# A change to a kernel

A Trainium2 kernel in Tile for eight cores. Each change is traced through the code before it is run; then its result is given, and at the end why.

## The inputs

From the reference program:

~~~python
kernel_name = 'mk_macaron_d1_jaxref_r8_82418e'
~~~

The reference program's inputs, by name, type and shape, before any split over the cores:

~~~text
L0_attn_u: bfloat16 [1, 2048, 256]
L0_attn_W_in: bfloat16 [1160, 256]
L0_attn_conv_w: bfloat16 [640, 4]
L0_attn_conv_b: bfloat16 [640]
L0_attn_dt_bias: bfloat16 [8]
L0_attn_A_log: bfloat16 [8]
L0_attn_D_param: bfloat16 [8]
L0_attn_norm_w: bfloat16 [512]
L0_attn_W_out: bfloat16 [256, 512]
L0_ffn_W_q: bfloat16 [256, 128]
L0_ffn_keys: bfloat16 [2, 64, 64]
L0_ffn_down_embed: bfloat16 [512, 256]
L0_ffn_up_embed: bfloat16 [512, 256]
L0_ffn_gate_w: bfloat16 [256, 1024]
L0_ffn_up_w: bfloat16 [256, 1024]
L0_ffn_down_w: bfloat16 [1024, 256]
~~~

## The kernel

This version passes the check below. Parts that the changes do not touch are left out, as marked.

~~~python
import ml_dtypes
import numpy as np
from concourse import mybir
import concourse.bass as bass
from concourse.libnrt import (
    PhysicalAddress,
    get_dma_mask_from_physical,
    logical_to_physical_core_id,
)
BF = mybir.dt.bfloat16
F32 = mybir.dt.float32
ACT = mybir.ActivationFunctionType
ALU = mybir.AluOpType
ENG = mybir.EngineType
GROUPS = [list(range(8))]
NEG = -1.0e30
def input_shard_spec():
    return {}
def _mask_table():
    tab = np.zeros((8, 16), np.float32)
    for c in range(8):
        tab[c, 0:c] = 1.0
        tab[c, 8 + c : 16] = 1.0
    return tab
def _const_table():
    t = np.zeros((128, 416), np.float32)
    i = np.arange(128)
    t[:, 0:128] = np.eye(128)
    t[:, 128:256] = i[:, None] <= i[None, :]
    t[:, 256:384] = np.where(i[:, None] <= i[None, :], 0.0, NEG)
    for b in range(3):
        for k in range(16):
            t[32 * b + k, 384 + k] = 1.0
            t[32 * b + k, 400 + k] = -1.0
    return t.astype(ml_dtypes.bfloat16)
class K:
    def __init__(self, tc, ins, out, sb, pp):
        self.tc, self.nc, self.ins, self.out = tc, tc.nc, ins, out
        self.sb, self.pp = sb, pp
    def ps(self, name, dtype=F32):
        return self.pp.tile([128, 512 if dtype == F32 else 1024], dtype, tag="ps", name=name)
    def warm(self, n):
        for _ in range(n):
            self.nc.tensor.matmul(self.wps[:], self.zero[:, 0:128], self.zero[:], start=True, stop=True)
    def t(self, shape, dtype, name):
        return self.sb.tile(list(shape), dtype, name=name)
    def load(self):
        nc, ins, t = self.nc, self.ins, self.t
# ... lines 49 to 53 left out
        self.cwn = t([128, 5, 4], BF, "cwn")
        self.x = t([128, 2, 256], BF, "x")
        self.xq = t([128, 2, 256], BF, "xq")
        self.keys = t([128, 64], BF, "keys")
        self.wq = t([128, 2, 128], BF, "wq")
        self.gw = [t([128, 2, 512], BF, f"gw{i}") for i in range(2)]
        self.uw = [t([128, 2, 512], BF, f"uw{i}") for i in range(2)]
# ... lines 61 to 64 left out
        self.woT = t([128, 4, 256], BF, "woT")
        self.wdn = t([8, 256], BF, "wdn")
        self.nw = t([128, 4], BF, "nw")
        self.cb = t([1, 640], BF, "cb")
        self.dtb = t([1, 8], BF, "dtb")
        self.alog = t([128, 8], BF, "alog")
        self.dpar = t([128, 8], BF, "dpar")
        self.mtab = t([128, 16], F32, "mtab")
        a, s, g = nc.scalar, nc.sync, nc.gpsimd
        pid = s.partition_id()
        s.dma_start(out=self.x[:], in_=u[bass.ds(pid * 256, 256), :].rearrange("(t p) d -> p t d", p=128))
        s.dma_start(out=self.xq[:], in_=u.rearrange("(s r) d -> r s d", s=2)[bass.ds(pid * 128, 128), :, :])
        a.dma_start(out=self.cA[:], in_=ca[:, :])
        a.dma_start(out=self.cwn[:], in_=ins["L0_attn_conv_w"].rearrange("(b p) k -> p b k", p=128))
        a.dma_start(out=self.wq[:], in_=ins["L0_ffn_W_q"].rearrange("(k p) j -> p k j", p=128))
        a.dma_start(out=self.keys[:], in_=ins["L0_ffn_keys"].rearrange("t d k -> (t d) k"))
        a.dma_start(out=self.wcn[:], in_=win[512:1152, :].rearrange("(b p) d -> p b d", p=128))
        cols = lambda name, i: ins[name][:, i * 512 : (i + 1) * 512].rearrange("(k p) j -> p k j", p=128)
        for i in range(2):
            s.dma_start(out=self.gw[i][:], in_=cols("L0_ffn_gate_w", i))
# ... lines 85 to 97 left out
        self.ident = self.cA[:, 0:128]
# ... lines 99 to 101 left out
    def late_loads(self):
        nc, ins, g = self.nc, self.ins, self.nc.gpsimd
        g.dma_start(out=self.nw[:], in_=ins["L0_attn_norm_w"].rearrange("(k p) -> p k", p=128))
        g.dma_start(out=self.dpar[:], in_=ins["L0_attn_D_param"][:].unsqueeze(0).broadcast_to((128, 8)))
        tab = nc.inline_tensor(_mask_table(), name="mtab_d")
        pid = g.partition_id()
        g.dma_start(out=self.mtab[:], in_=tab[bass.ds(pid, 1), :].broadcast_to((128, 16)))
    def diag(self, eng, b):
        for tap in range(4):
            eng.tensor_scalar(self.dg[b][:, tap, :], self.ident, self.cwf[:, b, tap : tap + 1], None, ALU.mult)
    def wconv_mm(self, b, k):
        p = self.ps("wc")
        self.nc.tensor.matmul(p[:], self.wcn[:, b, k * 128 : (k + 1) * 128], self.dg[b][:].rearrange("p a c -> p (a c)"), start=True, stop=True)
        return p
    def wconv_ev(self, b, k, p, eng):
        eng(self.wconv[:, k, :, b * 128 : (b + 1) * 128], p[:].rearrange("p (a c) -> p a c", a=4))
    def wconv_piece(self, b, k, eng=None):
        self.wconv_ev(b, k, self.wconv_mm(b, k), eng or self.nc.scalar.copy)
    def stats(self, src, st, mv, i):
        self.nc.vector.bn_stats(st[:, i, :], src)
        self.nc.vector.bn_aggr(mv[:, i, :], st[:, i, :])
    def rstd(self, dst, src, scale=1.0):
        a = self.nc.scalar
        a.activation(dst, src, ACT.Ln, scale=scale, bias=self.eps[:])
        a.activation(dst, dst, ACT.Exp, scale=-0.5)
    def norm(self, src, mv, rs, xn, i):
        self.nc.vector.tensor_scalar(xn[:, i, :], src, mv[:, i, 0:1], rs[:, i : i + 1], ALU.subtract, ALU.mult)
    def transpose_tile(self, pv, xn_i, t):
        for k in range(2):
            self.nc.tensor.transpose(pv[:, k, t, :], xn_i[:, k * 128 : (k + 1) * 128], self.ident)
    def gate_mm(self, xT, c2):
        nc = self.nc
        pg, pu = self.ps("pg"), self.ps("pu")
        gv, uv = (p[:].rearrange("p (a l) -> p a l", a=2) for p in (pg, pu))
        for w, v in ((self.gw, gv), (self.uw, uv)):
            for a in range(2):
                ch = c2 * 2 + a
                for k in range(2):
                    nc.tensor.matmul(v[:, a, :], w[ch // 4][:, k, (ch % 4) * 128 : (ch % 4 + 1) * 128], xT[:, k, :], start=k == 0, stop=k == 1)
        return gv, uv
    def gate_act(self, gv, nm):
        sg = self.sb.tile([128, 2, 256], BF, tag=nm + "sg", bufs=4, name="sg")
        self.nc.scalar.activation(sg[:], gv, ACT.Silu)
        return sg
    def gate_mul(self, sg, uv, hT, c2):
        self.nc.vector.tensor_tensor(hT[:, c2 * 2 : c2 * 2 + 2, :], sg[:], uv, ALU.mult)
    def gate_chunk(self, xT, c2, hT, nm):
        gv, uv = self.gate_mm(xT, c2)
        sg = self.gate_act(gv, nm)
        self.gate_mul(sg, uv, hT, c2)
    def dots(self, xT, sd, c2):
        nc = self.nc
        p = self.ps("dots")
        pv = p[:].rearrange("p (a l) -> p a l", a=2)
        for a in range(2):
            ch = c2 * 2 + a
            for k in range(2):
                nc.tensor.matmul(pv[:, a, :], self.deT[:, k, ch * 128 : (ch + 1) * 128], xT[:, k, :], start=k == 0, stop=k == 1)
        nc.scalar.activation(sd[:, c2 * 2 : c2 * 2 + 2, :], pv, ACT.Silu)
    def route_mm(self, qs):
        rp = self.ps("r")
        for e in range(2):
            self.nc.tensor.matmul(rp[:, e * 128 : (e + 1) * 128], qs[:, e, :], self.KB[:], start=True, stop=True)
        return rp
    def route_copy(self, rp, nm):
        R = self.t([128, 2, 2, 64], F32, f"{nm}R")
        self.nc.scalar.copy(R[:].rearrange("p e s k -> p (e s k)"), rp[:, 0:256])
        return R
    def route_a(self, R, nm):
        nc, t, v = self.nc, self.t, self.nc.vector
        m8 = t([128, 2, 2, 8], F32, f"{nm}m8")
        for e in range(2):
            for s in range(2):
                v.max(m8[:, e, s, :], R[:, e, s, :])
        nmx = t([128, 2], F32, f"{nm}nmx")
        v.scalar_tensor_tensor(nmx[:], m8[:, :, 0, 0], -1.0, m8[:, :, 1, 0], ALU.mult, ALU.subtract)
        nb = nmx[:].unsqueeze(2).broadcast_to((128, 2, 8))
        rx = t([128, 2, 8], F32, f"{nm}rx")
        mx = t([128, 2, 8], F32, f"{nm}mx")
        v.tensor_tensor(rx[:], R[:, :, 0, 0:8], nb, ALU.add)
        v.tensor_tensor(mx[:], m8[:, :, 0, :], nb, ALU.add)
        S = t([128, 2, 8, 64], F32, f"{nm}S")
        def s_of(e, eng):
            eng.tensor_tensor(S[:, e], rx[:, e, :].unsqueeze(2).broadcast_to((128, 8, 64)), R[:, e, 1, :].unsqueeze(1).broadcast_to((128, 8, 64)), ALU.add)
        s_of(1, nc.gpsimd)
        cand = t([128, 2, 8, 8], F32, f"{nm}cand")
        v.tensor_tensor(cand[:], mx[:].unsqueeze(3).broadcast_to((128, 2, 8, 8)), m8[:, :, 1, :].unsqueeze(2).broadcast_to((128, 2, 8, 8)), ALU.add)
        top = t([128, 2, 8], F32, f"{nm}top")
        for e in range(2):
            v.max(top[:, e, :], cand[:, e].rearrange("p a b -> p (a b)"))
        s_of(0, v)
        return top, S
    def route_exp(self, r, nm):
        nc, t = self.nc, self.t
        top, S = r
        ex = t([128, 2, 8], F32, f"{nm}ex")
        nc.scalar.activation(ex[:], top[:], ACT.Exp)
        E = t([128, 2, 512], F32, f"{nm}E")
        for e in range(2):
            nc.scalar.activation(E[:, e], S[:, e].rearrange("p a b -> p (a b)"), ACT.Exp)
        return ex, E
    def route_z(self, ex, nm):
        t, v, a = self.t, self.nc.vector, self.nc.scalar
        z = t([128, 2], F32, f"{nm}z")
        v.tensor_reduce(z[:], ex[:], mybir.AxisListType.X, ALU.add)
        rz = t([128, 2], F32, f"{nm}rz")
        v.reciprocal(rz[:], z[:])
        dg = t([128, 2, 128], BF, f"{nm}dg")
        for e in range(2):
            a.activation(dg[:, e], self.ident, ACT.Copy, scale=rz[:, e : e + 1])
        return z, dg
    def route_p(self, r, z, E, nm):
        t, v = self.t, self.nc.vector
        top, S = r
        P = t([128, 2, 512], BF, f"{nm}P")
        acc = t([128, 2], F32, f"{nm}acc")
        for e in range(2):
            Sf = S[:, e].rearrange("p a b -> p (a b)")
            v.scalar_tensor_tensor(P[:, e, 0:511], Sf[:, 0:511], top[:, e, 7:8], E[:, e, 0:511], ALU.is_ge, ALU.mult, accum_out=acc[:, e : e + 1])
            v.tensor_tensor(P[:, e, 511:512], z[:, e : e + 1], acc[:, e : e + 1], ALU.subtract)
        return P
    def apply_mm(self, P, dg):
        p = self.ps("pT")
        pv = p[:].rearrange("p (c l) -> p c l", c=4)
        for ch in range(4):
            self.nc.tensor.matmul(pv[:, ch, :], P[:, ch * 128 : (ch + 1) * 128], dg, start=True, stop=True)
        return pv
    def apply_mul(self, pv, sd, hT, e, tt):
        sl = slice(tt * 64, tt * 64 + 64)
        sdv = sd[:].rearrange("p c (l two) -> p c l two", two=2)
        hv = hT[:, 8:12, :].rearrange("p c (l two) -> p c l two", two=2)
        self.nc.vector.tensor_tensor(hv[:, :, sl, e], sdv[:, :, sl, e], pv[:, :, sl], ALU.mult)
    def ffn_tail(self, hT, sd, r, ex, E, z, dg, nm, fin, mid=None):
        TT = (1, 0)
        po = {tt: self.ps(f"po{tt}") for tt in TT}
        for tt in TT:
            self.down(po[tt], hT, tt, 0, 8)
        P = self.route_p(r, z, E, nm)
        if mid:
            mid()
        pv = [self.apply_mm(P[:, e], dg[:, e]) for e in range(2)]
        self.warm(2)
        for tt in TT:
            for e in range(2):
                self.apply_mul(pv[e], sd, hT, e, tt)
            self.down(po[tt], hT, tt, 8, 12)
        for tt in TT:
            fin(tt, po[tt])
    def down(self, po, hT, t, c0, c1):
        for ch in range(c0, c1):
            w = self.dw[:, ch, :] if ch < 8 else self.ue[:, ch - 8, :]
            self.nc.tensor.matmul(po[:, 0:256], hT[:, ch, t * 128 : (t + 1) * 128], w, start=ch == 0, stop=ch == 11)
    def gather(self, dst, src, **kw):
        tc = self.tc
        with tc.collective(replica_groups=GROUPS, shared_outs=[dst], sems=1) as cc:
            (s,) = cc.sems
            inc = cc.remote_dma_broadcast_einops(dst, src, remote_sem=s, **kw)
            cc.wait_inc(s, inc, acquire=[dst])
    def phys(self, arm, r):
        return logical_to_physical_core_id(arm.logical - arm.logical % 8 + r, arm.node_id_4)
    def send(self, cc, arm, r, dst, src, sem):
        pa = PhysicalAddress.from_phys(self.phys(arm, r), node_id=arm.node_id_4)
        mask = get_dma_mask_from_physical(arm.pa.phys, pa.phys)
        cc.remote_dma(dst, src, remote_sem=sem, pid=pa.pnc, routing_id=pa.rid, dma_engine_mask=mask)
    def incs(self, arm, srcs, r):
        return sum(bin(get_dma_mask_from_physical(self.phys(arm, s), self.phys(arm, r))).count("1") for s in srcs)
    def prep(self):
        nc, t = self.nc, self.t
        v, g, a = nc.vector, nc.gpsimd, nc.scalar
        self.eps = t([128, 1], F32, "eps")
        self.ones_r = t([1, 128], BF, "ones_r")
        self.ones_f = t([128, 128], F32, "ones_f")
        self.upper = t([128, 128], F32, "upper")
        self.KB = t([128, 128], BF, "KB")
        self.c3 = t([96, 128], BF, "c3")
        self.selp = t([96, 2, 4, 2, 64], BF, "selp")
        self.wconv = t([128, 2, 4, 640], BF, "wconv")
        self.wdtT = t([128, 2, 8], BF, "wdtT")
        self.aneg = t([128, 8], F32, "aneg")
        self.cwf = t([128, 5, 4], F32, "cwf")
        self.nwf = t([128, 4], F32, "nwf")
        self.dg = [t([128, 4, 128], BF, f"dgc{b}") for b in range(5)]
        self.H1 = t([128, 9, 6], BF, "H1")
        self.sp = [t([128, 11, 4], F32, f"sp{i}") for i in range(3)]
        self.FIN = t([128, 2, 7, 256], BF, "FIN")
        a.preload_act_table_set("natural_log_exp_and_others")
        self.zero = t([128, 512], BF, "zero")
        self.wps = self.pp.tile([128, 512], F32, tag="warm", bufs=1, name="warm")
        v.memset(self.zero[:], 0.0)
        self.warm(11)
        v.memset(self.c3[:], 0.0)
        v.memset(self.KB[:], 0.0)
        v.memset(self.ones_r[:], 1.0)
        v.memset(self.ones_f[:], 1.0)
        v.memset(self.H1[:, 0, :], 0.0)
        v.memset(self.eps[:], 1e-5)
        for sp in self.sp:
            v.memset(sp[:], 1.0)
    def run(self):
        tc, nc, t = self.tc, self.nc, self.t
        v, g, a, T = nc.vector, nc.gpsimd, nc.scalar, nc.tensor
        TT = (1, 0)
        self.load()
        self.prep()
        v.tensor_copy(self.cwf[:], self.cwn[:])
        self.diag(v, 0)
        self.diag(v, 1)
        for b in (2, 3, 4):
            self.diag(g, b)
        st = t([128, 4, 6], F32, "f1st")
        mv = t([128, 4, 2], F32, "f1mv")
        rs = t([128, 4], F32, "f1rs")
        xn = t([128, 4, 256], BF, "f1xn")
        xT = t([128, 2, 256], BF, "xT1")
        xqT = t([128, 2, 256], BF, "xqT")
        src = [self.x[:, 0, :], self.x[:, 1, :], self.xq[:, 0, :], self.xq[:, 1, :]]
        def feat(i0):
            p = self.ps("tp", BF)
            pv = p[:, 0:512].rearrange("p (k t l) -> p k t l", k=2, t=2)
            for j in range(2):
                self.norm(src[i0 + j], mv, rs, xn, i0 + j)
                self.transpose_tile(pv, xn[:, i0 + j, :], j)
            return p
        for i in (0, 1):
            self.stats(src[i], st, mv, i)
        self.rstd(rs[:, 0:2], mv[:, 0:2, 1])
        for i in (2, 3):
            self.stats(src[i], st, mv, i)
        self.rstd(rs[:, 2:4], mv[:, 2:4, 1])
        a.preload_act_table_set("silu_and_others")
        w00 = self.wconv_mm(0, 0)
        self.warm(5)
        w01 = self.wconv_mm(0, 1)
        fx = feat(0)
        fq = feat(2)
        flat = lambda ap: ap.rearrange("p k l -> p (k l)")
        v.tensor_copy(flat(xT[:]), fx[:, 0:512])
        a.copy(flat(xqT[:]), fq[:, 0:512])
        self.wconv_ev(0, 0, w00, v.tensor_copy)
        hT = t([128, 12, 256], BF, "f1hT")
        sd = t([128, 4, 256], BF, "f1sd")
        gu0 = self.gate_mm(xT, 0)
        v.tensor_copy(self.KB[0:64, 0:64], self.keys[0:64, :])
        v.tensor_copy(self.KB[64:128, 64:128], self.keys[64:128, :])
        self.wconv_ev(0, 1, w01, v.tensor_copy)
        g.tensor_copy(self.upper[:], self.cA[:, 128:256])
        g.tensor_copy(self.selp[:], self.sel.rearrange("p (t j h) -> p t h j", t=2, j=2).unsqueeze(4).broadcast_to((96, 2, 4, 2, 64)))
        sg0 = self.gate_act(gu0[0], "f1")
        qp = self.ps("q")
        for e in range(2):
            for s in range(2):
                for k in range(2):
                    T.matmul(qp[64 * s : 64 * s + 64, e * 128 : (e + 1) * 128], self.wq[:, k, 64 * e : 64 * e + 64], xqT[:, k, s * 128 : (s + 1) * 128], start=k == 0, stop=k == 1)
        qs = t([128, 2, 128], BF, "f1qs")
        a.copy(qs[:].rearrange("p a b -> p (a b)"), qp[:, 0:256])
        self.gate_mul(sg0, gu0[1], hT, 0)
        gu1 = self.gate_mm(xT, 1)
        rp = self.route_mm(qs)
        sg1 = self.gate_act(gu1[0], "f1")
        R = self.route_copy(rp, "f1")
        self.gate_mul(sg1, gu1[1], hT, 1)
        r = self.route_a(R, "f1")
        self.wconv_piece(1, 0)
        self.gate_chunk(xT, 2, hT, "f1")
        self.wconv_piece(1, 1)
        self.gate_chunk(xT, 3, hT, "f1")
        self.wconv_piece(2, 0)
        self.dots(xT, sd, 0)
        self.dots(xT, sd, 1)
        a.preload_act_table_set("natural_log_exp_and_others")
        ex, E = self.route_exp(r, "f1")
        z, dg = self.route_z(ex, "f1")
        a.activation(self.aneg[:], self.alog[:], ACT.Exp)
        self.late_loads()
        g.memset(self.FIN[:], 0.0)
        g.tensor_copy(self.nwf[:], self.nw[:])
        for k in range(4):
            g.tensor_scalar(self.woT[:, k, :], self.woT[:, k, :], self.nwf[:, k : k + 1], None, ALU.mult)
        x1 = t([128, 2, 256], F32, "x1")
        def mid():
            for b, k in ((2, 1), (3, 0), (3, 1), (4, 0), (4, 1)):
                self.wconv_piece(b, k)
            pd_ = self.ps("pwd", BF)
            self.warm(4)
            for k in range(2):
                T.transpose(pd_[:, k * 8 : k * 8 + 8], self.wdn[:, k * 128 : (k + 1) * 128], self.ident[0:8, 0:8])
            v.tensor_copy(self.wdtT[:].rearrange("p k h -> p (k h)"), pd_[:, 0:16])
            v.tensor_scalar(self.aneg[:], self.aneg[:], -1.0, None, ALU.mult)
        lnt = self.ln_alloc("m")
        def fin(tt, po):
            v.scalar_tensor_tensor(x1[:, tt, :], po[:, 0:256], 0.5, self.x[:, tt, :], ALU.mult, ALU.add)
            self.ln_stats(x1, lnt, tt)
        self.ffn_tail(hT, sd, r, ex, E, z, dg, "f1", fin, mid)
        x2, lnt = self.mamba(x1, lnt)
        self.ffn2(x2, lnt)
    def ln_alloc(self, nm):
        t = self.t
        return t([128, 2, 6], F32, nm + "st"), t([128, 2, 2], F32, nm + "mv"), t([128, 2], F32, nm + "rs"), t([128, 2, 256], BF, nm + "xn")
    def ln_stats(self, x, lnt, tt):
        st, mv, rs, xn = lnt
        self.stats(x[:, tt, :], st, mv, tt)
        self.rstd(rs[:, tt : tt + 1], mv[:, tt, 1:2])
    def ln_feat(self, x, lnt, tt):
        st, mv, rs, xn = lnt
        self.norm(x[:, tt, :], mv, rs, xn, tt)
        p = self.ps("tp", BF)
        pv = p[:, 0:256].rearrange("p (k t l) -> p k t l", k=2, t=1)
        self.transpose_tile(pv, xn[:, tt, :], 0)
        return p[:, 0:256].rearrange("p (k l) -> p k l", k=2)
    def mamba(self, x1, lnt):
        tc, nc, t = self.tc, self.nc, self.t
        v, g, a, T = nc.vector, nc.gpsimd, nc.scalar, nc.tensor
        TT = (1, 0)
# ... lines 415 to 425 left out
        def conv_begin(tt):
            px[tt], pb[tt] = self.ps(f"px{tt}"), self.ps(f"pb{tt}")
            T.matmul(px[tt][:], self.ones_r[:], self.cb[:, 0:512], start=True, stop=False)
            T.matmul(pb[tt][:, 0:128], self.ones_r[:], self.cb[:, 512:640], start=True, stop=False)
        def conv(tt, taps):
            for tap in taps:
                for k in range(2):
                    last = tap == 0 and k == 1
                    lw = xm[:, k, 1 + tap + tt * 128 : 129 + tap + tt * 128]
                    T.matmul(px[tt][:], lw, self.wconv[:, k, tap, 0:512], start=False, stop=last)
                    T.matmul(pb[tt][:, 0:128], lw, self.wconv[:, k, tap, 512:640], start=False, stop=last)
        def z_proj(tt):
            pz = self.ps("pz")
            for k in range(2):
                T.matmul(pz[:], xm[:, k, 4 + tt * 128 : 132 + tt * 128], self.wzT[:, k, :], start=k == 0, stop=k == 1)
            return pz
# ... lines 442 to 450 left out
        pz1 = z_proj(1)
        v.tensor_copy(xm[:, :, 4:132], pk)
        self.gather(H1[:, 1:9, :], h1[:].rearrange("p k c -> p (k c)"), repeat="R p f -> S p R f")
        for tt in TT:
            for k in range(2):
                T.matmul(dv[:, tt, :], xm[:, k, 4 + tt * 128 : 132 + tt * 128], self.wdtT[:, k, :], start=k == 0, stop=False)
            T.matmul(dv[:, tt, :], self.ones_r[:], self.dtb[:], start=False, stop=True)
        dt = t([128, 2, 8], F32, "dt")
        a.activation(dt[:], dv, ACT.Softplus)
# ... lines 460 to 462 left out
        pid = v.partition_id()
# ... lines 464 to 476 left out
        r2 = t([16, 128], F32, "r2")
        mid = t([16, 128], BF, "mid")
# ... lines 479 to 489 left out
        ET = t([128, 8, 4], F32, "ET")
# ... lines 491 to 501 left out
        def bc_silu(tt):
            a.activation(bc[:, tt, 0:64], pb[tt][:, 0:64], ACT.Silu)
            a.activation(bc[:, tt, 64:192].rearrange("p (a b) -> p a b", a=2), pb[tt][:, 64:128].unsqueeze(1).broadcast_to((128, 2, 64)), ACT.Silu)
        def bc_T(tt):
            ptb = self.ps("ptb", BF)
            T.transpose(ptb[0:64, 0:128], bc[:, tt, 0:64], self.ident)
            T.transpose(ptb[:, 128:256], bc[:, tt, 64:192], self.ident)
            return ptb
        def bc_copy(tt, ptb):
            v.tensor_copy(bT[:, tt * 128 : (tt + 1) * 128], ptb[0:64, 0:128])
            v.tensor_copy(cT[:, tt * 128 : (tt + 1) * 128], ptb[:, 128:256])
# ... lines 513 to 538 left out
        L = t([128, 2, 8, 128], BF, "L")
        selp = lambda tt, h: self.selp[:, tt, h].rearrange("p a b -> p (a b)")
        cTb = lambda tt: cT[:, tt * 128 : (tt + 1) * 128].unsqueeze(1).broadcast_to((128, 4, 128))
        def e_block(i):
            p = self.ps("pE")
            pv = p[:].rearrange("p (h l) -> p h l", h=4)
            for h in range(4):
                T.matmul(pv[:, h, :], selp(min(i, 1), h), c3[:], start=True, stop=i < 2)
                if i == 2:
                    T.matmul(pv[:, h, :], selp(0, h), c3[:, 127:128].broadcast_to((96, 128)), start=False, stop=True)
            a.activation(ecum[:, i], pv, ACT.Exp)
        def d_block(tt, hh):
            p = self.ps("pD")
            pv = p[:].rearrange("p (h l) -> p h l", h=4)
            o = tt * 8 + hh * 4
            T.matmul(p[:], c3[:], self.nsel[:, o : o + 4].unsqueeze(2).broadcast_to((96, 4, 128)), start=True, stop=False)
            for h in range(4):
                T.matmul(pv[:, h, :], self.sel[:, o + h : o + h + 1].broadcast_to((96, 128)), c3[:], start=False, stop=False)
            T.matmul(p[:], self.ident, self.negm.unsqueeze(1).broadcast_to((128, 4, 128)), start=False, stop=True)
            a.activation(L[:, tt, hh * 4 : hh * 4 + 4, :], pv, ACT.Exp)
        def ce_mul(i):
            v.tensor_tensor(ce[:, i], ecum[:, i], cTb(min(i, 1)), ALU.mult)
        def l_mul(tt):
            v.tensor_tensor(L[:, tt], L[:, tt], cb[:, tt : tt + 1, :].broadcast_to((128, 8, 128)), ALU.mult)
        pys = {}
        def y_diag(tt):
            for j in range(2):
                py = pys[tt, j] = self.ps(f"py{tt}{j}")
                T.matmul(py[:, 0:256], self.ident, xD[:, tt, j * 256 : (j + 1) * 256], start=True, stop=False)
                for h in range(4):
                    hd = 4 * j + h
                    T.matmul(py[:, h * 64 : (h + 1) * 64], L[:, tt, hd, :], xdt[:, tt, hd * 64 : (hd + 1) * 64], start=False, stop=False)
        def y_state(tt, i, s, stop):
            for j in range(2):
                b = j * 64
                for h in range(4):
                    T.matmul(pys[tt, j][:, h * 64 : (h + 1) * 64], ce[b : b + 64, i, h, :], s[b : b + 64, h * 64 : (h + 1) * 64], start=False, stop=stop and h == 3)
# ... lines 576 to 588 left out
        ST = t([128, 8, 256], BF, "ST")
# ... lines 590 to 595 left out
        for tt in TT:
# ... lines 597 to 635 left out
        for tt in TT:
# ... lines 637 to 648 left out
        for tt in TT:
            po = self.ps("pout")
            for c in range(4):
                T.matmul(po[:, 0:256], yT[:, tt, c, :], self.woT[:, c, :], start=c == 0, stop=c == 3)
            v.scalar_tensor_tensor(x2[:, tt, :], po[:, 0:256], rms[:, tt : tt + 1], x1[:, tt, :], ALU.mult, ALU.add)
            self.ln_stats(x2, lnt, tt)
            self.warm(2 * tt)
        a.preload_act_table_set("silu_and_others")
        return x2, lnt
    def ffn2(self, x2, lnt):
        tc, nc, t = self.tc, self.nc, self.t
        v, g, a, T = nc.vector, nc.gpsimd, nc.scalar, nc.tensor
        TT = (1, 0)
        xT = t([128, 2, 256], BF, "xT2")
        self.warm(5)
        for tt in TT:
            pk = self.ln_feat(x2, lnt, tt)
            v.tensor_copy(xT[:, :, tt * 128 : (tt + 1) * 128], pk)
        qp = self.ps("q")
        qv = qp[:].rearrange("p (e l) -> p e l", e=2)
        for e in range(2):
            for d in range(2):
                for k in range(2):
                    T.matmul(qv[64 * d : 64 * d + 64, e, :], self.wq[:, k, 64 * e : 64 * e + 64], xT[:, k, :], start=k == 0, stop=k == 1)
        qd = t([128, 2, 2, 128], BF, "qd")
        for d in range(2):
            (v.tensor_copy if d else a.copy)(qd[:, d], qv[:, :, d * 128 : (d + 1) * 128])
        qs = t([128, 2, 128], BF, "f2qs")
        with tc.collective(replica_groups=GROUPS, shared_outs=[qs[:]], sems=1) as cc:
            (s,) = cc.sems
            for arm in tc.SwitchCoreId([ENG.Pool], n=128):
                rank = arm.logical % 8
                h = rank // 4
                for d in range(2):
                    self.send(cc, arm, 2 * (rank % 4) + d, qs[64 * h : 64 * h + 64].rearrange("p e l -> p (e l)"), qd[64 * h : 64 * h + 64, d].rearrange("p e l -> p (e l)"), s)
                cc.wait_inc(s, self.incs(arm, (rank // 2, 4 + rank // 2), rank), acquire=[qs[:]])
        hT = t([128, 12, 256], BF, "f2hT")
        sd = t([128, 4, 256], BF, "f2sd")
        self.gate_chunk(xT, 0, hT, "f2")
        gu1 = self.gate_mm(xT, 1)
        rp = self.route_mm(qs)
        sg1 = self.gate_act(gu1[0], "f2")
        R = self.route_copy(rp, "f2")
        r = self.route_a(R, "f2")
        self.gate_mul(sg1, gu1[1], hT, 1)
        for c2 in (2, 3):
            self.gate_chunk(xT, c2, hT, "f2")
        self.dots(xT, sd, 0)
        self.dots(xT, sd, 1)
        a.preload_act_table_set("exp_and_others")
        ex, E = self.route_exp(r, "f2")
        z, dg = self.route_z(ex, "f2")
        fo = t([128, 2, 256], BF, "fin")
        FIN = self.FIN
        out = self.out[0].rearrange("(r t p) d -> t p r d", t=2, p=128)
        def fin(tt, po):
            v.scalar_tensor_tensor(fo[:, tt, :], po[:, 0:256], 0.5, x2[:, tt, :], ALU.mult, ALU.add)
        self.ffn_tail(hT, sd, r, ex, E, z, dg, "f2", fin)
        with tc.collective(replica_groups=GROUPS, shared_outs=[FIN[:]], sems=2, stream="fin") as cc:
            for arm in tc.SwitchCoreId([ENG.Pool], n=128):
                rank = arm.logical % 8
                if rank == 0:
                    cc.wait_entry_barrier(synchronizes=[])
                for tt in TT:
                    if rank:
                        self.send(cc, arm, 0, FIN[:, tt, rank - 1], fo[:, tt, :], cc.sems[tt])
                    else:
                        cc.wait_inc(cc.sems[tt], self.incs(arm, range(1, 8), 0), acquire=[FIN[:, tt]])
        for tt in TT:
            nc.sync.dma_start(out=out[tt][:, 0, :], in_=fo[:, tt, :])
        for tt in TT:
            nc.sync.dma_start(out=out[tt][:, 1:8, :], in_=FIN[:, tt])
def kernel(tc, ins, outs):
    with (
        tc.sbuf_pool(name="sb", bufs=1) as sb,
        tc.psum_pool(name="ps", bufs=7) as pp,
        tc.manual_schedule(),
    ):
        K(tc, ins, outs[0], sb, pp).run()
~~~

## The check

Each version is built for the chip and then run in the instruction-level simulator with its race detector on. The run must end, and the outputs must be finite and agree with the reference within bounds. A version can fail by a data race, a semaphore race, a deadlock, NaN or inf, wrong values, a read of memory that it has not written, or a refusal by the build. The simulator fills memory that was never written with NaN and refuses most reads of bytes that still belong to an earlier tile. Tile gives a tile its slot at its first write; tiles of one tag take their slots in the order in which the code first writes them, while other ready work may be reordered; a deadlock over slots is found when the kernel is built.

## Change 1, to the kernel above

~~~diff
--- before.py
+++ after.py
@@ -17,8 +17,9 @@
 def input_shard_spec():
     return {}
 def _mask_table():
-    tab = np.zeros((8, 16), np.float32)
+    tab = np.zeros((8, 18), np.float32)
     for c in range(8):
+        tab[c, 16 + c // 4] = 1.0
         tab[c, 0:c] = 1.0
         tab[c, 8 + c : 16] = 1.0
     return tab
@@ -54,7 +55,7 @@
         self.cwn = t([128, 5, 4], BF, "cwn")
         self.x = t([128, 2, 256], BF, "x")
         self.xq = t([128, 2, 256], BF, "xq")
-        self.keys = t([128, 64], BF, "keys")
+        self.keys = t([128, 2, 64], BF, "keys")
         self.wq = t([128, 2, 128], BF, "wq")
         self.gw = [t([128, 2, 512], BF, f"gw{i}") for i in range(2)]
         self.uw = [t([128, 2, 512], BF, f"uw{i}") for i in range(2)]
@@ -69,7 +70,7 @@
         self.dtb = t([1, 8], BF, "dtb")
         self.alog = t([128, 8], BF, "alog")
         self.dpar = t([128, 8], BF, "dpar")
-        self.mtab = t([128, 16], F32, "mtab")
+        self.mtab = t([128, 18], F32, "mtab")
         a, s, g = nc.scalar, nc.sync, nc.gpsimd
         pid = s.partition_id()
         s.dma_start(out=self.x[:], in_=u[bass.ds(pid * 256, 256), :].rearrange("(t p) d -> p t d", p=128))
@@ -77,7 +78,8 @@
         a.dma_start(out=self.cA[:], in_=ca[:, :])
         a.dma_start(out=self.cwn[:], in_=ins["L0_attn_conv_w"].rearrange("(b p) k -> p b k", p=128))
         a.dma_start(out=self.wq[:], in_=ins["L0_ffn_W_q"].rearrange("(k p) j -> p k j", p=128))
-        a.dma_start(out=self.keys[:], in_=ins["L0_ffn_keys"].rearrange("t d k -> (t d) k"))
+        for h in range(2):
+            a.dma_start(out=self.keys[64 * h : 64 * h + 64], in_=ins["L0_ffn_keys"].rearrange("t d k -> d t k"))
         a.dma_start(out=self.wcn[:], in_=win[512:1152, :].rearrange("(b p) d -> p b d", p=128))
         cols = lambda name, i: ins[name][:, i * 512 : (i + 1) * 512].rearrange("(k p) j -> p k j", p=128)
         for i in range(2):
@@ -105,7 +107,7 @@
         g.dma_start(out=self.dpar[:], in_=ins["L0_attn_D_param"][:].unsqueeze(0).broadcast_to((128, 8)))
         tab = nc.inline_tensor(_mask_table(), name="mtab_d")
         pid = g.partition_id()
-        g.dma_start(out=self.mtab[:], in_=tab[bass.ds(pid, 1), :].broadcast_to((128, 16)))
+        g.dma_start(out=self.mtab[:], in_=tab[bass.ds(pid, 1), :].broadcast_to((128, 18)))
     def diag(self, eng, b):
         for tap in range(4):
             eng.tensor_scalar(self.dg[b][:, tap, :], self.ident, self.cwf[:, b, tap : tap + 1], None, ALU.mult)
@@ -158,68 +160,68 @@
             for k in range(2):
                 nc.tensor.matmul(pv[:, a, :], self.deT[:, k, ch * 128 : (ch + 1) * 128], xT[:, k, :], start=k == 0, stop=k == 1)
         nc.scalar.activation(sd[:, c2 * 2 : c2 * 2 + 2, :], pv, ACT.Silu)
-    def route_mm(self, qs):
-        rp = self.ps("r")
+    def key_weights(self):
+        nc = self.nc
+        p = self.ps("wqT", BF)
+        for k in range(2):
+            nc.tensor.transpose(p[:, k * 128 : (k + 1) * 128], self.wq[:, k, :], self.ident)
+        nc.vector.tensor_copy(self.wqT[:].rearrange("p k f -> p (k f)"), p[:, 0:256])
+        w = [self.ps(f"wk{e}") for e in range(2)]
+        for k in range(2):
+            for e in range(2):
+                nc.tensor.matmul(w[e][:, k * 128 : (k + 1) * 128], self.wqT[64 * e : 64 * e + 64, k, :], self.keys[64 * e : 64 * e + 64].rearrange("p s k -> p (s k)"), start=True, stop=True)
+        return w
+    def route_scores(self, rv, RM, nm):
+        v = self.nc.vector
+        m8 = self.t([128, 2, 2, 8], F32, f"{nm}m8")
+        for x in range(2):
+            for y in range(2):
+                v.max(m8[:, x, y, :], rv[:, x, y, :])
+        top = m8[:, :, :, 0:1]
+        v.tensor_tensor(RM[:, :, :, 8:72], rv, top.broadcast_to((128, 2, 2, 64)), ALU.subtract)
+        v.tensor_tensor(RM[:, :, :, 0:8], m8[:], top.broadcast_to((128, 2, 2, 8)), ALU.subtract)
+    def outer(self, eng, dst, A, c0, n, e, op):
+        eng.tensor_tensor(dst, A[:, 0, e, c0 : c0 + 8].unsqueeze(2).broadcast_to((128, 8, n)), A[:, 1, e, c0 : c0 + n].unsqueeze(1).broadcast_to((128, 8, n)), op)
+    def route_exp(self, RM, nm):
+        XE = self.t([128, 2, 2, 72], F32, f"{nm}XE")
+        self.nc.scalar.activation(XE[:].rearrange("p a b c -> p (a b c)"), RM[:].rearrange("p a b c -> p (a b c)"), ACT.Exp)
+        return XE
+    def route_top(self, RM, XE, nm):
+        nc, t, v, g = self.nc, self.t, self.nc.vector, self.nc.gpsimd
+        S = t([128, 2, 8, 64], F32, f"{nm}S")
+        E = t([128, 2, 8, 64], F32, f"{nm}E")
+        cand = t([128, 2, 8, 8], F32, f"{nm}cand")
+        cE = t([128, 2, 8, 8], F32, f"{nm}cE")
+        top = t([128, 2, 8], F32, f"{nm}top")
+        junk = t([128, 2, 64], F32, f"{nm}junk")
+        z = t([128, 2], F32, f"{nm}z")
+        rz = t([128, 2], F32, f"{nm}rz")
+        dg = t([128, 2, 128], BF, f"{nm}dg")
+        flat = lambda ap: ap.rearrange("p a b -> p (a b)")
+        self.outer(g, S[:, 1], RM, 8, 64, 1, ALU.add)
         for e in range(2):
-            self.nc.tensor.matmul(rp[:, e * 128 : (e + 1) * 128], qs[:, e, :], self.KB[:], start=True, stop=True)
-        return rp
-    def route_copy(self, rp, nm):
-        R = self.t([128, 2, 2, 64], F32, f"{nm}R")
-        self.nc.scalar.copy(R[:].rearrange("p e s k -> p (e s k)"), rp[:, 0:256])
-        return R
-    def route_a(self, R, nm):
-        nc, t, v = self.nc, self.t, self.nc.vector
-        m8 = t([128, 2, 2, 8], F32, f"{nm}m8")
+            self.outer(g, E[:, e], XE, 8, 64, e, ALU.mult)
         for e in range(2):
-            for s in range(2):
-                v.max(m8[:, e, s, :], R[:, e, s, :])
-        nmx = t([128, 2], F32, f"{nm}nmx")
-        v.scalar_tensor_tensor(nmx[:], m8[:, :, 0, 0], -1.0, m8[:, :, 1, 0], ALU.mult, ALU.subtract)
-        nb = nmx[:].unsqueeze(2).broadcast_to((128, 2, 8))
-        rx = t([128, 2, 8], F32, f"{nm}rx")
-        mx = t([128, 2, 8], F32, f"{nm}mx")
-        v.tensor_tensor(rx[:], R[:, :, 0, 0:8], nb, ALU.add)
-        v.tensor_tensor(mx[:], m8[:, :, 0, :], nb, ALU.add)
-        S = t([128, 2, 8, 64], F32, f"{nm}S")
-        def s_of(e, eng):
-            eng.tensor_tensor(S[:, e], rx[:, e, :].unsqueeze(2).broadcast_to((128, 8, 64)), R[:, e, 1, :].unsqueeze(1).broadcast_to((128, 8, 64)), ALU.add)
-        s_of(1, nc.gpsimd)
-        cand = t([128, 2, 8, 8], F32, f"{nm}cand")
-        v.tensor_tensor(cand[:], mx[:].unsqueeze(3).broadcast_to((128, 2, 8, 8)), m8[:, :, 1, :].unsqueeze(2).broadcast_to((128, 2, 8, 8)), ALU.add)
-        top = t([128, 2, 8], F32, f"{nm}top")
+            self.outer(v, cand[:, e], RM, 0, 8, e, ALU.add)
         for e in range(2):
-            v.max(top[:, e, :], cand[:, e].rearrange("p a b -> p (a b)"))
-        s_of(0, v)
-        return top, S
-    def route_exp(self, r, nm):
-        nc, t = self.nc, self.t
-        top, S = r
-        ex = t([128, 2, 8], F32, f"{nm}ex")
-        nc.scalar.activation(ex[:], top[:], ACT.Exp)
-        E = t([128, 2, 512], F32, f"{nm}E")
+            v.max(top[:, e, :], flat(cand[:, e]))
+        self.outer(v, S[:, 0], RM, 8, 64, 0, ALU.add)
         for e in range(2):
-            nc.scalar.activation(E[:, e], S[:, e].rearrange("p a b -> p (a b)"), ACT.Exp)
-        return ex, E
-    def route_z(self, ex, nm):
-        t, v, a = self.t, self.nc.vector, self.nc.scalar
-        z = t([128, 2], F32, f"{nm}z")
-        v.tensor_reduce(z[:], ex[:], mybir.AxisListType.X, ALU.add)
-        rz = t([128, 2], F32, f"{nm}rz")
+            self.outer(v, cE[:, e], XE, 0, 8, e, ALU.mult)
+        for e in range(2):
+            v.scalar_tensor_tensor(junk[:, e], flat(cand[:, e]), top[:, e, 7:8], flat(cE[:, e]), ALU.is_ge, ALU.mult, accum_out=z[:, e : e + 1])
         v.reciprocal(rz[:], z[:])
-        dg = t([128, 2, 128], BF, f"{nm}dg")
         for e in range(2):
-            a.activation(dg[:, e], self.ident, ACT.Copy, scale=rz[:, e : e + 1])
-        return z, dg
-    def route_p(self, r, z, E, nm):
-        t, v = self.t, self.nc.vector
-        top, S = r
+            g.tensor_scalar(dg[:, e], self.ident, rz[:, e : e + 1], None, ALU.mult)
         P = t([128, 2, 512], BF, f"{nm}P")
         acc = t([128, 2], F32, f"{nm}acc")
-        for e in range(2):
-            Sf = S[:, e].rearrange("p a b -> p (a b)")
-            v.scalar_tensor_tensor(P[:, e, 0:511], Sf[:, 0:511], top[:, e, 7:8], E[:, e, 0:511], ALU.is_ge, ALU.mult, accum_out=acc[:, e : e + 1])
-            v.tensor_tensor(P[:, e, 511:512], z[:, e : e + 1], acc[:, e : e + 1], ALU.subtract)
-        return P
+        return S, E, top, z, dg, P, acc
+    def route_p(self, r, e):
+        v = self.nc.vector
+        S, E, top, z, dg, P, acc = r
+        flat = lambda ap: ap.rearrange("p a b -> p (a b)")
+        v.scalar_tensor_tensor(P[:, e, 0:511], flat(S[:, e])[:, 0:511], top[:, e, 7:8], flat(E[:, e])[:, 0:511], ALU.is_ge, ALU.mult, accum_out=acc[:, e : e + 1])
+        v.tensor_tensor(P[:, e, 511:512], z[:, e : e + 1], acc[:, e : e + 1], ALU.subtract)
     def apply_mm(self, P, dg):
         p = self.ps("pT")
         pv = p[:].rearrange("p (c l) -> p c l", c=4)
@@ -231,22 +233,29 @@
         sdv = sd[:].rearrange("p c (l two) -> p c l two", two=2)
         hv = hT[:, 8:12, :].rearrange("p c (l two) -> p c l two", two=2)
         self.nc.vector.tensor_tensor(hv[:, :, sl, e], sdv[:, :, sl, e], pv[:, :, sl], ALU.mult)
-    def ffn_tail(self, hT, sd, r, ex, E, z, dg, nm, fin, mid=None):
+    def ffn_tail(self, hT, sd, r, muls, fin, fill=lambda i: None):
         TT = (1, 0)
+        P, dg = r[5], r[4]
+        fill(0)
         po = {tt: self.ps(f"po{tt}") for tt in TT}
-        for tt in TT:
-            self.down(po[tt], hT, tt, 0, 8)
-        P = self.route_p(r, z, E, nm)
-        if mid:
-            mid()
+        for m in muls[:2]:
+            m()
+        for tt in TT:
+            self.down(po[tt], hT, tt, 0, 4)
         pv = [self.apply_mm(P[:, e], dg[:, e]) for e in range(2)]
-        self.warm(2)
+        fill(1)
+        for m in muls[2:]:
+            m()
+        for tt in TT:
+            self.down(po[tt], hT, tt, 4, 8)
+        fill(2)
         for tt in TT:
             for e in range(2):
                 self.apply_mul(pv[e], sd, hT, e, tt)
             self.down(po[tt], hT, tt, 8, 12)
         for tt in TT:
             fin(tt, po[tt])
+        fill(3)
     def down(self, po, hT, t, c0, c1):
         for ch in range(c0, c1):
             w = self.dw[:, ch, :] if ch < 8 else self.ue[:, ch - 8, :]
@@ -272,7 +281,10 @@
         self.ones_r = t([1, 128], BF, "ones_r")
         self.ones_f = t([128, 128], F32, "ones_f")
         self.upper = t([128, 128], F32, "upper")
-        self.KB = t([128, 128], BF, "KB")
+        self.wqT = t([128, 2, 128], BF, "wqT")
+        self.Wp = t([128, 2, 2, 2, 64], BF, "Wp")
+        self.Wsel = t([128, 4, 64], BF, "Wsel")
+        self.Ws2 = t([128, 4, 64], BF, "Ws2")
         self.c3 = t([96, 128], BF, "c3")
         self.selp = t([96, 2, 4, 2, 64], BF, "selp")
         self.wconv = t([128, 2, 4, 640], BF, "wconv")
@@ -290,7 +302,6 @@
         v.memset(self.zero[:], 0.0)
         self.warm(11)
         v.memset(self.c3[:], 0.0)
-        v.memset(self.KB[:], 0.0)
         v.memset(self.ones_r[:], 1.0)
         v.memset(self.ones_f[:], 1.0)
         v.memset(self.H1[:, 0, :], 0.0)
@@ -305,9 +316,11 @@
         self.prep()
         v.tensor_copy(self.cwf[:], self.cwn[:])
         self.diag(v, 0)
-        self.diag(v, 1)
-        for b in (2, 3, 4):
+        for b in (2, 3):
             self.diag(g, b)
+        def adiag(b, taps):
+            for tap in taps:
+                a.activation(self.dg[b][:, tap, :], self.ident, ACT.Copy, scale=self.cwf[:, b, tap : tap + 1])
         st = t([128, 4, 6], F32, "f1st")
         mv = t([128, 4, 2], F32, "f1mv")
         rs = t([128, 4], F32, "f1rs")
@@ -322,76 +335,75 @@
                 self.norm(src[i0 + j], mv, rs, xn, i0 + j)
                 self.transpose_tile(pv, xn[:, i0 + j, :], j)
             return p
+        wk = self.key_weights()
+        pd_ = self.ps("pwd", BF)
+        for k in range(2):
+            T.transpose(pd_[:, k * 8 : k * 8 + 8], self.wdn[:, k * 128 : (k + 1) * 128], self.ident[0:8, 0:8])
+        adiag(1, (0, 1))
         for i in (0, 1):
             self.stats(src[i], st, mv, i)
         self.rstd(rs[:, 0:2], mv[:, 0:2, 1])
+        for e in range(2):
+            a.copy(self.Wp[:, e].rearrange("p k s c -> p (k s c)"), wk[e][:, 0:256])
         for i in (2, 3):
             self.stats(src[i], st, mv, i)
         self.rstd(rs[:, 2:4], mv[:, 2:4, 1])
-        a.preload_act_table_set("silu_and_others")
+        a.activation(self.aneg[:], self.alog[:], ACT.Exp)
+        adiag(1, (2, 3))
         w00 = self.wconv_mm(0, 0)
-        self.warm(5)
+        self.warm(4)
+        fx = feat(0)
         w01 = self.wconv_mm(0, 1)
-        fx = feat(0)
         fq = feat(2)
         flat = lambda ap: ap.rearrange("p k l -> p (k l)")
         v.tensor_copy(flat(xT[:]), fx[:, 0:512])
         a.copy(flat(xqT[:]), fq[:, 0:512])
-        self.wconv_ev(0, 0, w00, v.tensor_copy)
+        self.wconv_ev(0, 0, w00, a.copy)
+        self.wconv_ev(0, 1, w01, a.copy)
+        v.tensor_copy(self.wdtT[:].rearrange("p k h -> p (k h)"), pd_[:, 0:16])
+        v.tensor_scalar(self.aneg[:], self.aneg[:], -1.0, None, ALU.mult)
+        self.diag(v, 4)
         hT = t([128, 12, 256], BF, "f1hT")
         sd = t([128, 4, 256], BF, "f1sd")
-        gu0 = self.gate_mm(xT, 0)
-        v.tensor_copy(self.KB[0:64, 0:64], self.keys[0:64, :])
-        v.tensor_copy(self.KB[64:128, 64:128], self.keys[64:128, :])
-        self.wconv_ev(0, 1, w01, v.tensor_copy)
         g.tensor_copy(self.upper[:], self.cA[:, 128:256])
         g.tensor_copy(self.selp[:], self.sel.rearrange("p (t j h) -> p t h j", t=2, j=2).unsqueeze(4).broadcast_to((96, 2, 4, 2, 64)))
-        sg0 = self.gate_act(gu0[0], "f1")
-        qp = self.ps("q")
-        for e in range(2):
-            for s in range(2):
-                for k in range(2):
-                    T.matmul(qp[64 * s : 64 * s + 64, e * 128 : (e + 1) * 128], self.wq[:, k, 64 * e : 64 * e + 64], xqT[:, k, s * 128 : (s + 1) * 128], start=k == 0, stop=k == 1)
-        qs = t([128, 2, 128], BF, "f1qs")
-        a.copy(qs[:].rearrange("p a b -> p (a b)"), qp[:, 0:256])
-        self.gate_mul(sg0, gu0[1], hT, 0)
-        gu1 = self.gate_mm(xT, 1)
-        rp = self.route_mm(qs)
-        sg1 = self.gate_act(gu1[0], "f1")
-        R = self.route_copy(rp, "f1")
-        self.gate_mul(sg1, gu1[1], hT, 1)
-        r = self.route_a(R, "f1")
-        self.wconv_piece(1, 0)
-        self.gate_chunk(xT, 2, hT, "f1")
-        self.wconv_piece(1, 1)
-        self.gate_chunk(xT, 3, hT, "f1")
-        self.wconv_piece(2, 0)
+        gu = [self.gate_mm(xT, 0)]
+        rp = self.ps("r")
+        rv = rp[:, 0:256].rearrange("p (s e k) -> p s e k", s=2, e=2)
+        for s in range(2):
+            for k in range(2):
+                T.matmul(rv[:, s], xqT[:, k, s * 128 : (s + 1) * 128], self.Wp[:, :, k, s, :], start=k == 0, stop=k == 1)
+        RM = t([128, 2, 2, 72], F32, "f1RM")
+        self.route_scores(rv, RM, "f1")
+        XE = self.route_exp(RM, "f1")
+        a.preload_act_table_set("silu_and_others")
+        r = self.route_top(RM, XE, "f1")
+        self.route_p(r, 0)
+        self.route_p(r, 1)
+        gu.append(self.gate_mm(xT, 1))
+        gu.append(self.gate_mm(xT, 2))
+        sg = [self.gate_act(gu[i][0], "f1") for i in range(3)]
+        muls = [lambda i=i: self.gate_mul(sg[i], gu[i][1], hT, i) for i in range(4)]
+        gu.append(self.gate_mm(xT, 3))
+        sg.append(self.gate_act(gu[3][0], "f1"))
         self.dots(xT, sd, 0)
         self.dots(xT, sd, 1)
-        a.preload_act_table_set("natural_log_exp_and_others")
-        ex, E = self.route_exp(r, "f1")
-        z, dg = self.route_z(ex, "f1")
-        a.activation(self.aneg[:], self.alog[:], ACT.Exp)
         self.late_loads()
         g.memset(self.FIN[:], 0.0)
         g.tensor_copy(self.nwf[:], self.nw[:])
-        for k in range(4):
-            g.tensor_scalar(self.woT[:, k, :], self.woT[:, k, :], self.nwf[:, k : k + 1], None, ALU.mult)
+        Wv = self.Wp[:].rearrange("p e k s c -> p (e k) s c")
+        g.tensor_scalar(self.Wsel[:], Wv[:, :, 0, :], self.mtab[:, 16:17], None, ALU.mult)
+        g.tensor_scalar(self.Ws2[:], Wv[:, :, 1, :], self.mtab[:, 17:18], None, ALU.mult)
+        g.tensor_tensor(self.Wsel[:], self.Wsel[:], self.Ws2[:], ALU.add)
         x1 = t([128, 2, 256], F32, "x1")
-        def mid():
-            for b, k in ((2, 1), (3, 0), (3, 1), (4, 0), (4, 1)):
+        def fill(i):
+            for b, k in (((1, 0), (1, 1), (2, 0)), ((2, 1), (3, 0)), ((3, 1),), ((4, 0), (4, 1)))[i]:
                 self.wconv_piece(b, k)
-            pd_ = self.ps("pwd", BF)
-            self.warm(4)
-            for k in range(2):
-                T.transpose(pd_[:, k * 8 : k * 8 + 8], self.wdn[:, k * 128 : (k + 1) * 128], self.ident[0:8, 0:8])
-            v.tensor_copy(self.wdtT[:].rearrange("p k h -> p (k h)"), pd_[:, 0:16])
-            v.tensor_scalar(self.aneg[:], self.aneg[:], -1.0, None, ALU.mult)
         lnt = self.ln_alloc("m")
         def fin(tt, po):
             v.scalar_tensor_tensor(x1[:, tt, :], po[:, 0:256], 0.5, self.x[:, tt, :], ALU.mult, ALU.add)
             self.ln_stats(x1, lnt, tt)
-        self.ffn_tail(hT, sd, r, ex, E, z, dg, "f1", fin, mid)
+        self.ffn_tail(hT, sd, r, muls, fin, fill)
         x2, lnt = self.mamba(x1, lnt)
         self.ffn2(x2, lnt)
     def ln_alloc(self, nm):
@@ -451,6 +463,8 @@
         pz1 = z_proj(1)
         v.tensor_copy(xm[:, :, 4:132], pk)
         self.gather(H1[:, 1:9, :], h1[:].rearrange("p k c -> p (k c)"), repeat="R p f -> S p R f")
+        for k in range(4):
+            g.tensor_scalar(self.woT[:, k, :], self.woT[:, k, :], self.nwf[:, k : k + 1], None, ALU.mult)
         for tt in TT:
             for k in range(2):
                 T.matmul(dv[:, tt, :], xm[:, k, 4 + tt * 128 : 132 + tt * 128], self.wdtT[:, k, :], start=k == 0, stop=False)
@@ -652,8 +666,7 @@
                 T.matmul(po[:, 0:256], yT[:, tt, c, :], self.woT[:, c, :], start=c == 0, stop=c == 3)
             v.scalar_tensor_tensor(x2[:, tt, :], po[:, 0:256], rms[:, tt : tt + 1], x1[:, tt, :], ALU.mult, ALU.add)
             self.ln_stats(x2, lnt, tt)
-            self.warm(2 * tt)
-        a.preload_act_table_set("silu_and_others")
+        a.preload_act_table_set("exp_and_others")
         return x2, lnt
     def ffn2(self, x2, lnt):
         tc, nc, t = self.tc, self.nc, self.t
@@ -664,46 +677,48 @@
         for tt in TT:
             pk = self.ln_feat(x2, lnt, tt)
             v.tensor_copy(xT[:, :, tt * 128 : (tt + 1) * 128], pk)
-        qp = self.ps("q")
-        qv = qp[:].rearrange("p (e l) -> p e l", e=2)
-        for e in range(2):
-            for d in range(2):
-                for k in range(2):
-                    T.matmul(qv[64 * d : 64 * d + 64, e, :], self.wq[:, k, 64 * e : 64 * e + 64], xT[:, k, :], start=k == 0, stop=k == 1)
-        qd = t([128, 2, 2, 128], BF, "qd")
-        for d in range(2):
-            (v.tensor_copy if d else a.copy)(qd[:, d], qv[:, :, d * 128 : (d + 1) * 128])
-        qs = t([128, 2, 128], BF, "f2qs")
-        with tc.collective(replica_groups=GROUPS, shared_outs=[qs[:]], sems=1) as cc:
+        rp = self.ps("r2")
+        rv = rp[:, 0:256].rearrange("p (d e k) -> p d e k", d=2, e=2)
+        for d in TT:
+            for k in range(2):
+                T.matmul(rv[:, d], xT[:, k, d * 128 : (d + 1) * 128], self.Wsel[:].rearrange("p (e k) c -> p e k c", e=2)[:, :, k, :], start=k == 0, stop=k == 1)
+        RMs = t([128, 2, 2, 72], F32, "f2RMs")
+        RM = t([128, 2, 2, 72], F32, "f2RM")
+        self.route_scores(rv, RMs, "f2")
+        row = lambda ap: ap.rearrange("p e c -> p (e c)")
+        with tc.collective(replica_groups=GROUPS, shared_outs=[RM[:]], sems=1) as cc:
             (s,) = cc.sems
             for arm in tc.SwitchCoreId([ENG.Pool], n=128):
                 rank = arm.logical % 8
-                h = rank // 4
                 for d in range(2):
-                    self.send(cc, arm, 2 * (rank % 4) + d, qs[64 * h : 64 * h + 64].rearrange("p e l -> p (e l)"), qd[64 * h : 64 * h + 64, d].rearrange("p e l -> p (e l)"), s)
-                cc.wait_inc(s, self.incs(arm, (rank // 2, 4 + rank // 2), rank), acquire=[qs[:]])
+                    self.send(cc, arm, 2 * (rank % 4) + d, row(RM[:, rank // 4]), row(RMs[:, d]), s)
+                cc.wait_inc(s, self.incs(arm, (rank // 2, 4 + rank // 2), rank), acquire=[RM[:]])
         hT = t([128, 12, 256], BF, "f2hT")
         sd = t([128, 4, 256], BF, "f2sd")
-        self.gate_chunk(xT, 0, hT, "f2")
-        gu1 = self.gate_mm(xT, 1)
-        rp = self.route_mm(qs)
-        sg1 = self.gate_act(gu1[0], "f2")
-        R = self.route_copy(rp, "f2")
-        r = self.route_a(R, "f2")
-        self.gate_mul(sg1, gu1[1], hT, 1)
-        for c2 in (2, 3):
-            self.gate_chunk(xT, c2, hT, "f2")
+        gu = [self.gate_mm(xT, 0)]
+        th = t([128, 2, 256], BF, "f2th")
+        thg = t([128, 2, 256], BF, "f2thg")
+        a.activation(th[:], gu[0][0], ACT.Tanh, scale=0.5)
+        v.scalar_tensor_tensor(thg[:], th[:], 1.0, gu[0][0], ALU.add, ALU.mult)
+        v.scalar_tensor_tensor(hT[:, 0:2, :], thg[:], 0.5, gu[0][1], ALU.mult, ALU.mult)
+        XE = self.route_exp(RM, "f2")
+        a.preload_act_table_set("silu_and_others")
+        r = self.route_top(RM, XE, "f2")
+        sg = [None]
+        for i in (1, 2, 3):
+            gu.append(self.gate_mm(xT, i))
+            sg.append(self.gate_act(gu[i][0], "f2"))
+        muls = [lambda: None] + [lambda i=i: self.gate_mul(sg[i], gu[i][1], hT, i) for i in (1, 2, 3)]
+        muls[1], m1 = (lambda: (m1(), self.route_p(r, 0))), muls[1]
+        muls[2], m2 = (lambda: (m2(), self.route_p(r, 1))), muls[2]
         self.dots(xT, sd, 0)
         self.dots(xT, sd, 1)
-        a.preload_act_table_set("exp_and_others")
-        ex, E = self.route_exp(r, "f2")
-        z, dg = self.route_z(ex, "f2")
         fo = t([128, 2, 256], BF, "fin")
         FIN = self.FIN
         out = self.out[0].rearrange("(r t p) d -> t p r d", t=2, p=128)
         def fin(tt, po):
             v.scalar_tensor_tensor(fo[:, tt, :], po[:, 0:256], 0.5, x2[:, tt, :], ALU.mult, ALU.add)
-        self.ffn_tail(hT, sd, r, ex, E, z, dg, "f2", fin)
+        self.ffn_tail(hT, sd, r, muls, fin)
         with tc.collective(replica_groups=GROUPS, shared_outs=[FIN[:]], sems=2, stream="fin") as cc:
             for arm in tc.SwitchCoreId([ENG.Pool], n=128):
                 rank = arm.logical % 8
~~~

### Trace

1. Hunks in diff order.
 - `_mask_table` gains columns 16 and 17. `mtab` becomes [128, 18] and its load broadcasts 18 columns.
 - `keys` becomes [128, 2, 64], loaded by two DMAs of 64 partitions each.
 - `route_mm`, `route_copy`, `route_a`, `route_z` go. `key_weights`, `route_scores`, `outer`, `route_exp`, `route_top` and a per-`e` `route_p(r, e)` arrive. Tiles: `wqT`, `m8`, `XE`, `S`, `E`, `cand`, `cE`, `top`, `junk`, `z`, `rz`, `dg`, `P`, `acc`.
 - `ffn_tail` takes `muls` and `fill`, and reads `P, dg = r[5], r[4]`.
 - `prep`: `KB` goes; `wqT`, `Wp`, `Wsel`, `Ws2` come.
 - `run`: `dg[1]` on ScalarE, `dg[4]` on VectorE, `pwd` early, scores through `Wp`, both `route_p` calls before the gates, `fill` stages.
 - `mamba`: the `woT` scaling moves after the gather; the preloaded set becomes `exp_and_others`.
 - `ffn2`: scores through `Wsel`, exchange of `RM`, tanh form of Silu for chunk 0, wrapped `muls`.

2. Selector table. For c = 0, c // 4 = 0 and column 16 is 1; for c = 3 column 16; for c = 4 and c = 7 column 17. `tab[c, 8 + c : 16] = 1.0` stops at 16, so the new columns stay clean. `Wsel` = `Wv[:, :, 0, :]` times column 16 plus `Wv[:, :, 1, :]` times column 17, which picks s = rank // 4. `late_loads` writes `mtab` earlier on the same path. This agrees with the exchange below.

3. Key weights. `p` holds two bf16 transposes of `wq[:, k, :]`, so `wqT[j, k, f]` has j on partitions. For e the rows 64e to 64e+63 are the queries of that e, and `keys[64 * e : 64 * e + 64]` is [d, t, k] repeated in both halves. Both operands start at partition 0 or 64. The result [128, 128] lands in `w[e][:, k * 128 ...]` and becomes `Wp[:, e, k, s, c]`. Each group is one matmul with start and stop, so a second start in the bank clears bits but loses no data. The writer of `Wp` is `a.copy(self.Wp[:, e]...)`, ahead of the scores.

4. First FFN scores. `rv[:, s]` is [128, 2, 64], and `self.Wp[:, :, k, s, :]` is [128, 2, 64]. The s = 0 group closes at k = 1 before s = 1 opens with start, so no partial sum loses its bits. In `route_scores` each VectorE op has one PSUM input (`rv`) and `m8` in SBUF; the Trainium skill's PSUM page allows at most one PSUM tensor input. GpSimd's operands (`RM`, `XE`, `ident`, `rz`) are all SBUF.

5. PSUM slots in FFN 1: is there a cycle? The seven slots first take `wqT`, `wk0`, `wk1`, `pwd`, `w00`, `fx`, `w01`; `fq` follows once `wqT` has been copied. `gu[0]` uses released `wk` slots. Then come `rp` and `gu[1]`, `gu[2]`: held are six gate tiles plus `rp`, which makes 7. `gu[3]` needs two slots; `rp` is released by `route_scores` and `pg0` to `pg2` by the three `gate_act` calls, none of which needs later TensorE work. Strict rotation would ask `pu0` to leave early, but the old tail held `po1` and `po0` across five `wc` tiles and `pwd`, which rotation could not serve; slots therefore come from whichever are free.

6. Tail of FFN 1. Four `pu` are held; the `dots` and `fill(0)` tiles pass through the other three. `po` gets a slot only at its first write, in `down`, after `muls[:2]` released `pu0` and `pu1`. Then `pu2`, `pu3`, `po1`, `po0`, `pv0`, `pv1` make 6, leaving one slot for the `fill(1)` pieces, each drained by a ScalarE copy. `muls[2:]` then frees two. No cycle.

7. Data order in FFN 1. `down(po, hT, tt, 0, 4)` reads chunks 0 to 3, written by `muls[0]` and `muls[1]`. `down` 4 to 8 follows `muls[2]` and `muls[3]`. `P[:, 0]` and `P[:, 1]` come from `self.route_p(r, 0)` and `self.route_p(r, 1)`, called before the tail. `dg[1]`, taps 0 to 3, is written by two `adiag` calls, `dg[2]` and `dg[3]` by GpSimd, `dg[4]` by `self.diag(v, 4)`, all before their pieces in `fill`.

8. `woT` scaling sits after the gather and before the `pout` matmuls; `nwf` was written in `run`. The tracked dependency orders it.

9. Exchange in `ffn2`. Rank 0 sends d = 0, 1 to ranks 0, 1 into `RM[:, 0]`; rank 3 to 6 and 7 into `RM[:, 0]`; rank 4 to 0 and 1 into `RM[:, 1]`; rank 7 to 6 and 7 into `RM[:, 1]`. Rank 0 awaits sources 0 and 4, rank 7 awaits 3 and 7. Both halves of `RM` arrive, and `row(RMs[:, d])` is 144 elements on each side. `acquire=[RM[:]]` precedes `route_exp`.

10. Chunk 0 of FFN 2: th = tanh(g/2), thg = (th + 1)·g, then 0.5·thg·u, which equals silu(g)·u. Each VectorE instruction reads one PSUM tensor. Tanh belongs to `exp_and_others` by the Trainium skill's "ScalarE: Activation LUTs".

11. The wrapped `muls` in `ffn2`. The list is `[lambda: None]` followed by the multiplies for i = 1, 2, 3, so four entries, indices 0 to 3. `muls[1], m1 = (lambda: (m1(), self.route_p(r, 0))), muls[1]` evaluates the right side first, so m1 is the old entry and does not recurse. The same holds for m2, with `self.route_p(r, 1)` at index 2. No other call of `route_p` stands in `ffn2`.

12. Does every half of `P` have a writer before its read? The tail runs `for m in muls[:2]`: index 0 does nothing; index 1 does the chunk 1 multiply and `route_p(r, 0)`, which writes `P[:, 0]`, columns 0 to 510 and 511. Then `down` 0 to 4. Then `pv = [self.apply_mm(P[:, e], dg[:, e]) for e in range(2)]`. With e = 0 the four matmuls read written bytes. With e = 1 they read `P[:, 1, 0:128]` up to `P[:, 1, 384:512]`. Only afterwards does `for m in muls[2:]` run index 2 and `route_p(r, 1)`.

13. Could dependency tracking or an earlier tile supply those bytes? `P = t([128, 2, 512], BF, f"{nm}P")` carries the name `f2P`, its own tag, and differs from `f1P`. `route_top` only declares it. The matmuls come earlier in code than the write, so the write is ordered after the read rather than before it. On every schedule `P[:, 1]` of `f2P` is read with no writer. The values would be NaN fill.

14. Ranking. The slot, bank, exchange and operand checks close. The unwritten read of `P[:, 1]` in the second FFN is certain and comes before any NaN it could cause reaches `fo`. The forecast is a failure by reading never-written memory, with NaN as its downstream sign.

Verdict before the run: it reads memory that it has not written, or goes out of bounds (chance of passing: 3 in 100).

### Result

The version read memory that it had not written, or went out of bounds.

~~~text
concourse.bass_interp.WorkerFailure: Worker process crashed during simulation: 1 (exit code 1), 2 (exit code 1), 3 (exit code 1), 4 (exit code 1), 5 (exit code 1), 6 (exit code 1), 7 (exit code 1), 8 (exit code 1)
Worker 1 raised RuntimeError: Attempt to read data for sbuf tensor f2P_1310 (id: 145) accessed memory that's uninitialized
(The other workers' errors are in this exception's `raised`, and on stderr.)
~~~

## Trying a fix

Steps 12 and 13 already found this fault: the message's `f2P_1310`, reported by worker 1, is the `f2P` tile, whose half `P[:, 1]` `apply_mm` reads before `muls[2]` runs `route_p(r, 1)`. A repair must run both halves inside `muls[:2]`; FFN 1 already writes both before its tail.

~~~diff
--- before.py
+++ after.py
@@ -710,6 +710,5 @@
             sg.append(self.gate_act(gu[i][0], "f2"))
         muls = [lambda: None] + [lambda i=i: self.gate_mul(sg[i], gu[i][1], hT, i) for i in (1, 2, 3)]
-        muls[1], m1 = (lambda: (m1(), self.route_p(r, 0))), muls[1]
-        muls[2], m2 = (lambda: (m2(), self.route_p(r, 1))), muls[2]
+        muls[1], m1 = (lambda: (m1(), self.route_p(r, 0), self.route_p(r, 1))), muls[1]
         self.dots(xT, sd, 0)
         self.dots(xT, sd, 1)
~~~

`muls[1]` now writes both halves of `P` before `pv` reads them, so the read gains its writer. `route_p` touches SBUF only and its inputs come from `route_top`, so it takes no PSUM slot: `pu2`, `pu3`, `po1`, `po0` and two `pT` tiles make 6 of 7. The remaining risk is a value error the crash hid, chiefly scores through the bf16 `Wp` and `Wsel` changing a top-8 choice, or a race later in `ffn2`. Chance of passing: 86 in 100.

The patched version passed the check.

The run confirms that the slots close, that no other fault shows and that the values agree, in the simulator and not on a chip. The patch cures the fault. It gives up holding `route_p(r, 1)` back until after the chunk 2 multiply. "must run both halves inside `muls[:2]`" is too strong: any repair that traces the write of `P[:, 1]` before its read would remove this fault, a reordering inside `ffn_tail` included, as long as its slots still close.

## Why change 1 failed

The deciding rule, from the code and the result, is that Tile draws dependencies from the order of the code: a write traced after a read cannot supply it. Before the change `ffn_tail` itself called `route_p` for both halves ahead of `apply_mm`. On a chip (not run) the failing version's matmuls would take whatever bytes lay in SBUF as routing weights for half of the tokens.

The trace in hindsight. The forecast was right, by the real cause. Steps 11 and 12 decided it, by setting the wrapped entries against the two slices of `muls`; step 13 closed the other sources of those bytes.

Two details are loose, and neither touches the verdict. Step 1 puts both `route_p` calls of `run` "before the gates", but `gu = [self.gate_mm(xT, 0)]` stands ahead of them; the gate activations and the later `gate_mm` calls follow. Step 4 says that each VectorE op in `route_scores` has one PSUM input, but the last subtraction reads only `m8`; the limit of at most one still holds.

Step 5's view that free slots are taken in any order was an inference from the old tail. The failing version was built and reached the simulator, so its slots closed. The patched version settles the doubts over exchange and values, for the simulator only.

To carry over. When a helper runs a list of callbacks in slices, and some callbacks also produce a tile that the helper reads, check for each caller that the producing entry falls in a slice run before the read, half by half of the tile.
